# A change to a kernel

A Trainium2 kernel in raw Bass. Each change is traced through the code before it is run; then its result is given, and at the end why.

## The inputs

From the reference program:

~~~python
kernel_name = 'mk_dlrm_tower_d1_rec_r8_547c8e'
~~~

The reference program's inputs, by name, type and shape:

~~~text
r_bottom_output: float32 [512, 128]
ids: int32 [512, 26]
tbl_0: float32 [125000, 128]
tbl_1: float32 [1000, 128]
tbl_2: float32 [1000, 128]
tbl_3: float32 [12500, 128]
tbl_4: float32 [1000, 128]
tbl_5: float32 [12500, 128]
tbl_6: float32 [12500, 128]
tbl_7: float32 [12500, 128]
tbl_8: float32 [1250, 128]
tbl_9: float32 [12500, 128]
tbl_10: float32 [12500, 128]
tbl_11: float32 [12500, 128]
tbl_12: float32 [1250, 128]
tbl_13: float32 [1250, 128]
tbl_14: float32 [12500, 128]
tbl_15: float32 [1250, 128]
tbl_16: float32 [1000, 128]
tbl_17: float32 [1000, 128]
tbl_18: float32 [1000, 128]
tbl_19: float32 [1250, 128]
tbl_20: float32 [1000, 128]
tbl_21: float32 [1000, 128]
tbl_22: float32 [1250, 128]
tbl_23: float32 [1250, 128]
tbl_24: float32 [1000, 128]
tbl_25: float32 [1000, 128]
W_top1: float32 [479, 512]
b_top1: float32 [512]
W_top2: float32 [512, 256]
b_top2: float32 [256]
W_top3: float32 [256, 1]
~~~

## The kernel

This version passes the check below.

~~~python
from contextlib import ExitStack
import concourse.bass as bass
from concourse import mybir
F32 = mybir.dt.float32
F32R = mybir.dt.float32r
I32 = mybir.dt.int32
ALU = mybir.AluOpType
ACT = mybir.ActivationFunctionType
B = 512
D = 128
TABLES = 26
NF = TABLES + 1
LANES = 128
TILES = B // LANES
Q = 4
QP = 32
FP = 28
U = LANES // Q
LOOKED_UP = [1, 2, 4, 8, 16, 17, 12, 18, 20, 13, 21, 24, 15, 25]
LONG = [8, 12, 13, 15]
NL = len(LOOKED_UP)
GATHERED = [i for i in range(TABLES) if i not in LOOKED_UP]
NG = len(GATHERED)
SLOTS = [0] + [i + 1 for i in GATHERED + LOOKED_UP]
GROUP = 4
GROUPS = [range(a, min(a + GROUP, NG + 1)) for a in range(1, NG + 1, GROUP)]
TURNS = len(GROUPS)
KP = 125
KCS = (8, 10)
MAX_KC = max(KCS)
MAX_HALF = MAX_KC // 2
SPREAD = 112
DELTAS = NF // 2
ZG = 9
ZC = NF // ZG
ZK = ZG * DELTAS
H1, H2 = 512, 256
M1, M2 = H1 // 128, H2 // 128
UNIT = 16
UNITS = U // UNIT
STEPS = 4
STEP = U // STEPS
BANKS = 2
GPS = 3
TOP = 3
LOOK = 4
WARM_UP = 3
WARM_ON = 4
OH_RING = 4
HL_RING = 2
RAW_RING = 3
ID_RING = 4
def slot_of(j):
    return 1 + NG + j
def chunks(j):
    return KCS[1] if LOOKED_UP[j] in LONG else KCS[0]
def row_column(j, c):
    return (KCS[0] if LOOKED_UP[j] in LONG else 0) + c
def work_order():
    order = []
    behind = {1: (0, 0), 3: (0, 1), 4: (0, 2), 6: (1, 0), 7: (1, 1), 9: (1, 2), 10: (2, 0), 12: (2, 1), 13: (2, 2)}
    order += [("compare", 0, 0)]
    for j in range(NL):
        if j + 1 < NL:
            order.append(("compare", j + 1, 0))
        order.append(("look", j, 0))
        if j in behind:
            order.append(("turn", *behind[j]))
    order += [("bottom", 0, 0), ("bottom", 0, 1),
              ("gram", 0, 0), ("turn", 3, 0), ("gram", 0, 1), ("bottom", 1, 0), ("gram", 0, 2), ("turn", 3, 1), ("gram", 0, 3),
              ("gram", 1, 0), ("turn", 3, 2), ("gram", 1, 1), ("pairs", 0, 0), ("gram", 1, 2),
              ("l1", 0, 0), ("l1", 0, 1), ("gram", 1, 3), ("l1", 0, 2), ("l1", 0, 3), ("bottom", 1, 1),
              ("gram", 2, 0), ("l2", 0, 0), ("gram", 2, 1), ("l2", 0, 1), ("pairs", 1, 0), ("bottom", 2, 0),
              ("gram", 2, 2), ("l1", 1, 0), ("l1", 1, 1), ("gram", 2, 3), ("l1", 1, 2), ("l1", 1, 3), ("bottom", 2, 1),
              ("gram", 3, 0), ("l2", 1, 0), ("gram", 3, 1), ("pairs", 2, 0), ("l2", 1, 1), ("l3", 0, 0),
              ("gram", 3, 2), ("l1", 2, 0), ("l1", 2, 1), ("gram", 3, 3), ("l1", 2, 2), ("l1", 2, 3),
              ("bottom", 3, 0), ("bottom", 3, 1), ("l3", 1, 0), ("l2", 2, 0), ("l2", 2, 1), ("pairs", 3, 0),
              ("l3", 2, 0), ("l1", 3, 0), ("l1", 3, 1), ("l1", 3, 2), ("l1", 3, 3), ("l2", 3, 0), ("l2", 3, 1),
              ("l3", 3, 0)]
    return order
ORDER = work_order()
USES = [s for s in ORDER if s[0] in ("turn", "pairs", "l2", "l3")]
def bank(step, i, part=0):
    return USES.index((step, i, part)) % BANKS
def gram_bank(t, unit):
    return (UNITS * t + unit) % GPS
def top_bank(n):
    return GPS + n % TOP
def paired(j):
    return j % 2 == 1
def turn_count(t, g):
    return TURNS * t + g + 1
def tower(nc, bottom, ids, ids_t, tables, w1, b1, w2, b2, w3, out):
    ctx = ExitStack()
    with ctx:
        def sb(name, shape, dt=F32):
            return ctx.enter_context(nc.sbuf_tensor(name, shape, dt))
        def sem(name):
            return ctx.enter_context(nc.semaphore(name))
        with (nc.sbuf_tensor("far", [KP, 2, B], F32) as far, nc.sbuf_tensor("first_i", [1, B], I32) as first_i,
              nc.sbuf_tensor("first_f", [1, B], F32R) as first_f, nc.sbuf_tensor("ones", [1, 128], F32R) as ones):
            pass
        gram = sb("gram", [128, 2, NF, U])
        pairs = sb("pairs", [128, NF - 1 + DELTAS, QP])
        ids_sb = sb("ids_sb", [128, TILES * TABLES], I32)
        bot = sb("bot", [128, B])
        rows = sb("rows", [128, TILES, NG, D])
        emb = sb("emb", [128, TILES, LANES, FP])
        z = sb("z", [128, NF * DELTAS])
        zt = sb("zt", [ZK, 2, ZC, LANES])
        h1 = sb("h1", [128, 2, M1, LANES])
        h2 = sb("h2", [128, 2, M2, LANES])
        y = sb("y", [1, B])
        raw = sb("raw", [KP, RAW_RING, MAX_KC * D])
        hi = sb("hi", [KP, HL_RING, MAX_KC * D], F32R)
        lo = sb("lo", [KP, HL_RING, MAX_KC * D], F32R)
        ids_b = sb("ids_b", [128, ID_RING, B], I32)
        onehot = sb("onehot", [KP, OH_RING, MAX_HALF, B], F32R)
        row_i = sb("row_i", [KP, sum(KCS)], I32)
        row_f = sb("row_f", [KP, sum(KCS)])
        scrap = sb("scrap", [KP, 1])
        neg_row = sb("neg_row", [KP, sum(KCS)])
        ident = sb("ident", [128, 128])
        w1z = sb("w1z", [ZK, ZC, H1])
        w1b = sb("w1b", [128, H1])
        w2_sb = sb("w2_sb", [128, M1, H2])
        w3_sb = sb("w3_sb", [128, M2])
        b1_sb = sb("b1_sb", [128, M1])
        b2_sb = sb("b2_sb", [128, M2])
        ring = ctx.enter_context(nc.psum_tensor("ring", [128, BANKS, 512], F32))
        acc = ctx.enter_context(nc.psum_tensor("acc", [128, GPS + TOP, 512], F32))
        ids_in = sem("ids_in")
        bot_in = sem("bot_in")
        w_in = sem("w_in")
        first_raw_in = sem("first_raw_in")
        raw_in = [sem(f"raw_in{k}") for k in range(RAW_RING)]
        idb_in = [sem(f"idb_in{k}") for k in range(ID_RING)]
        rows_in = [[sem(f"rows_in{t}_{g}") for g in range(TURNS)] for t in range(TILES)]
        out_done = sem("out_done")
        ident_set = sem("ident_set")
        ones_set = sem("ones_set")
        row_set = sem("row_set")
        row_ready = sem("row_ready")
        hi_ready = sem("hi_ready")
        lo_ready = sem("lo_ready")
        first_in = sem("first_in")
        first_ready = sem("first_ready")
        ids_spread = sem("ids_spread")
        far_ready = sem("far_ready")
        oh_dve = sem("oh_dve")
        oh_act = sem("oh_act")
        oh_used = sem("oh_used")
        turned = sem("turned")
        emb_look = sem("emb_look")
        emb_bot = sem("emb_bot")
        emb_turned = sem("emb_turned")
        gram_done = sem("gram_done")
        cut_act = sem("cut_act")
        cut_dve = sem("cut_dve")
        pairs_ready = sem("pairs_ready")
        z_ready = sem("z_ready")
        pairs_done = sem("pairs_done")
        zt_ready = sem("zt_ready")
        l1_done = sem("l1_done")
        h1_ready = sem("h1_ready")
        l2_done = sem("l2_done")
        h2_act = sem("h2_act")
        h2_dve = sem("h2_dve")
        l3_done = sem("l3_done")
        y_ready = sem("y_ready")
        block = ctx.enter_context(nc.Block())
        @block.sync
        def _(sp):
            def load_ids(j):
                if j >= ID_RING:
                    sp.wait_ge(oh_dve, 2 * (j - ID_RING + 1))
                    if j > ID_RING:
                        sp.wait_ge(far_ready, j - ID_RING + 1)
                sp.dma_start(ids_b[:, j % ID_RING, :],
                             ids_t[j:j + 1, :].broadcast_to([128, B])).then_inc(idb_in[j % ID_RING], 16)
            def load_rows(j, c0, c1, landed):
                table = tables[LOOKED_UP[j]].rearrange("(p k) d -> p (k d)", k=chunks(j))
                for p0, p1 in ((0, SPREAD), (SPREAD, KP)):
                    sp.dma_start(raw[p0:p1, j % RAW_RING, c0 * D:c1 * D],
                                 table[p0:p1, c0 * D:c1 * D]).then_inc(landed, 16)
            sp.dma_start(first_i[:], ids_t[0:1, :]).then_inc(first_in, 16)
            load_rows(0, 0, chunks(0) // 2, first_raw_in)
            load_ids(0)
            load_rows(0, chunks(0) // 2, chunks(0), raw_in[0])
            for j in range(1, NL):
                load_ids(j)
                if j >= RAW_RING:
                    sp.wait_ge(lo_ready, 2 * (j - RAW_RING + 1))
                load_rows(j, 0, chunks(j), raw_in[j % RAW_RING])
                if j == NL // 2 - 2:
                    sp.dma_start(bot[:], bottom).then_inc(bot_in, 16)
            sp.dma_start(w1z[:], w1[0:ZC * ZK, :].rearrange("(c k) n -> k c n", c=ZC)).then_inc(w_in, 16)
            sp.dma_start(w1b[:], w1[ZC * ZK:, :]).then_inc(w_in, 16)
            sp.dma_start(w2_sb[:], w2.rearrange("(c k) n -> k c n", c=M1)).then_inc(w_in, 16)
            sp.dma_start(w3_sb[:], w3).then_inc(w_in, 16)
            sp.dma_start(b1_sb[:], b1).then_inc(w_in, 16)
            sp.dma_start(b2_sb[:], b2).then_inc(w_in, 16)
            for t in range(TILES):
                sp.wait_ge(y_ready, t + 1)
                sp.dma_start(out[t * LANES:(t + 1) * LANES, :].rearrange("b o -> o b"),
                             y[:, t * LANES:(t + 1) * LANES]).then_inc(out_done, 16)
            sp.wait_ge(out_done, 16 * TILES)
        @block.gpsimd
        def _(pool):
            for a, n in ((0, KCS[0]), (KCS[0], KCS[1])):
                nc.gpsimd.iota(row_i[:, a:a + n], pattern=[[1, n]], base=0, channel_multiplier=n).then_inc(row_set, 1)
            pool.wait_ge(ones_set, 1)
            nc.gpsimd.affine_select(out=ident[:], in_=ident[:], compare_op=ALU.is_equal, fill=0.0, base=0,
                                    pattern=[[-1, 128]], channel_multiplier=1).then_inc(ident_set, 1)
            pool.wait_ge(ids_in, 16)
            for t in range(TILES):
                for g, slots in enumerate(GROUPS):
                    for slot in slots:
                        table = GATHERED[slot - 1]
                        col = t * TABLES + table
                        nc.gpsimd.indirect_dma_start(
                            out=rows[:, t, slot - 1, :], out_offset=None, in_=tables[table],
                            in_offset=bass.IndirectOffsetOnAxis(ap=ids_sb[:, col:col + 1], axis=0),
                        ).then_inc(rows_in[t][g], 16)
        @block.scalar
        def _(act):
            def split(j, half=0):
                if j >= HL_RING:
                    act.wait_ge(oh_used, 2 * (j - HL_RING + 1))
                if j == 0:
                    each = chunks(0) // 2 * D
                    act.wait_ge(raw_in[0] if half else first_raw_in, 32)
                    part = slice(half * each, (half + 1) * each)
                    nc.scalar.copy(hi[:, 0, part], raw[:, 0, part]).then_inc(hi_ready, 1)
                    return
                act.wait_ge(raw_in[j % RAW_RING], 32 * (j // RAW_RING + 1))
                nc.scalar.copy(hi[:, j % HL_RING, 0:chunks(j) * D], raw[:, j % RAW_RING, 0:chunks(j) * D]
                               ).then_inc(hi_ready, 2)
            act.dma_start(ids_sb[:], ids).then_inc(ids_in, 16)
            act.wait_ge(row_ready, 2)
            nc.scalar.activation(scrap[:], neg_row[:, 0:1], ACT.Abs)
            for step, t, part in ORDER:
                if step == "compare":
                    if t == 0:
                        split(0, 0)
                        act.wait_ge(ids_spread, 2)
                    else:
                        act.wait_ge(idb_in[t % ID_RING], 16 * (t // ID_RING + 1))
                    if t >= 2:
                        act.wait_ge(oh_act, t - 1)
                    c = row_column(t, 0)
                    of = ids_b[0:KP, t % ID_RING, :] if t else acc[0:KP, LOOK + 1, :]
                    nc.scalar.activation(far[:, t % 2, :], of, ACT.Abs, bias=neg_row[:, c:c + 1]).then_inc(far_ready, 1)
                    if 0 < t < HL_RING:
                        split(t)
                    act.wait_ge(far_ready, t + 1)
                    n = 2 * t
                    if n >= OH_RING:
                        act.wait_ge(oh_used, n - OH_RING + 1)
                    nc.scalar.activation(onehot[:, n % OH_RING, 0, :], far[:, t % 2, :], ACT.Relu,
                                         bias=1.0, scale=-1.0).then_inc(oh_act, 1)
                    if t == 0:
                        split(0, 1)
                elif step == "look":
                    if t + HL_RING < NL:
                        split(t + HL_RING)
                    first, n = (t - 1, 2) if paired(t) else (t, 1)
                    if paired(t) or t == NL - 1:
                        act.wait_ge(oh_used, 2 * (t + 1))
                        b = first % LOOK
                        nc.scalar.copy(emb[:, :, :, slot_of(first):slot_of(first) + n],
                                       acc[:, b:b + n, :].rearrange("d j (t p) -> d t p j", t=TILES)
                                       ).then_inc(emb_look, n)
                    if t == NL // 2:
                        act.wait_ge(bot_in, 16)
                        nc.scalar.copy(emb[:, :, :, 0].rearrange("d t (u q) -> d t q u", q=Q),
                                       bot[:].rearrange("d (t q u) -> d t q u", t=TILES, q=Q)).then_inc(emb_bot, 1)
                elif step == "turn":
                    act.wait_ge(turned, turn_count(t, part))
                    b = bank(step, t, part)
                    slots = GROUPS[part]
                    n = len(slots)
                    nc.scalar.copy(emb[:, t, :, slots[0]:slots[0] + n],
                                   ring[:, b, 0:n * LANES].rearrange("d (p f) -> d p f", f=n)
                                   ).then_inc(emb_turned, 1)
                elif step == "gram":
                    if part != STEPS // UNITS - 1:
                        continue
                    if t >= 2:
                        act.wait_ge(pairs_ready, 2 * (t - 1))
                    act.wait_ge(gram_done, t * UNITS + 1)
                    nc.scalar.copy(gram[:, t % 2, :, 0:UNIT].rearrange("p g u -> p u g"),
                                   acc[:, gram_bank(t, 0), 0:UNIT * NF].rearrange("p (u g) -> p u g", g=NF)
                                   ).then_inc(cut_act, 1)
                elif step == "pairs":
                    if t >= 2:
                        act.wait_ge(l1_done, 2 * (t - 1))
                    act.wait_ge(pairs_done, t + 1)
                    b = bank(step, t)
                    nc.scalar.copy(zt[:, t % 2, :, :], ring[0:ZK, b, 0:ZC * LANES].rearrange("k (c p) -> k c p", c=ZC)
                                   ).then_inc(zt_ready, 1)
                elif step == "l1":
                    if t == 0:
                        act.wait_ge(w_in, 16 * 6)
                    if t >= 2:
                        act.wait_ge(l2_done, M2 * (t - 1))
                    half, m = divmod(part, M1 // 2)
                    if m == 0:
                        continue
                    act.wait_ge(l1_done, 2 * t + half + 1)
                    for n in range(M1 // 2):
                        m = M1 // 2 * half + n
                        nc.scalar.activation(h1[:, t % 2, m, :], acc[:, top_bank(2 * t + half), n * LANES:(n + 1) * LANES],
                                             ACT.Relu, bias=b1_sb[:, m:m + 1]).then_inc(h1_ready, 1)
                elif step == "l2":
                    if t >= 2:
                        act.wait_ge(l3_done, t - 1)
                    if t == TILES - 1 and part == 1:
                        continue
                    b = bank(step, t, part)
                    act.wait_ge(l2_done, M2 * t + part + 1)
                    nc.scalar.activation(h2[:, t % 2, part, :], ring[:, b, 0:LANES], ACT.Relu,
                                         bias=b2_sb[:, part:part + 1]).then_inc(h2_act, 1)
                elif step == "l3":
                    b = bank(step, t)
                    act.wait_ge(l3_done, t + 1)
                    nc.scalar.copy(y[0:1, t * LANES:(t + 1) * LANES], ring[0:1, b, 0:LANES]).then_inc(y_ready, 1)
        @block.vector
        def _(dve):
            nc.vector.memset(ident[:], 1.0).then_inc(ones_set, 1)
            nc.vector.memset(ones[:].bitcast(F32), 1.0).then_inc(first_ready, 1)
            dve.wait_ge(row_set, 2)
            nc.vector.tensor_copy(row_f[:], row_i[:]).then_inc(row_ready, 1)
            nc.vector.tensor_scalar(neg_row[:], row_i[:], -1.0, None, ALU.mult).then_inc(row_ready, 1)
            dve.wait_ge(first_in, 16)
            nc.vector.tensor_copy(first_f[:], first_i[:]).then_inc(first_ready, 1)
            dve.wait_ge(row_ready, 2)
            def rest(t, start, end, halves):
                dve.wait_ge(hi_ready, 2 if end == chunks(t) * D and t == 0 else 2 * t + halves)
                if t >= HL_RING:
                    dve.wait_ge(oh_used, 2 * (t - HL_RING + 1))
                nc.vector.tensor_tensor(lo[:, t % HL_RING, start:end], raw[:, t % RAW_RING, start:end],
                                        hi[:, t % HL_RING, start:end].bitcast(F32),
                                        ALU.subtract).then_inc(lo_ready, halves)
            for step, t, part in ORDER:
                if step == "compare":
                    if t == 0:
                        dve.wait_ge(ids_spread, 1)
                    else:
                        dve.wait_ge(idb_in[t % ID_RING], 16 * (t // ID_RING + 1))
                    for half in range(2):
                        n = 2 * t + half
                        if n >= OH_RING:
                            dve.wait_ge(oh_used, n - OH_RING + 1)
                        if n == 1:
                            dve.wait_ge(idb_in[0], 16)
                        of = ids_b[0:KP, t % ID_RING, :] if n else acc[0:KP, LOOK, :]
                        for k in range(1 - half, chunks(t) // 2):
                            c = row_column(t, half * chunks(t) // 2 + k)
                            ins = nc.vector.tensor_scalar(onehot[:, n % OH_RING, k, :], of, row_f[:, c:c + 1], None,
                                                          ALU.is_equal)
                        ins.then_inc(oh_dve, 1)
                        if t == 0:
                            rest(0, half * chunks(0) // 2 * D, (half + 1) * chunks(0) // 2 * D, 1)
                        elif half == 0:
                            rest(t, 0, chunks(t) * D, 2)
                elif step == "gram":
                    if part != STEPS - 1:
                        continue
                    if t >= 2:
                        dve.wait_ge(pairs_ready, 2 * (t - 1))
                    dve.wait_ge(gram_done, t * UNITS + 2)
                    nc.vector.tensor_copy(gram[:, t % 2, :, UNIT:2 * UNIT].rearrange("p g u -> p u g"),
                                          acc[:, gram_bank(t, 1), 0:UNIT * NF].rearrange("p (u g) -> p u g", g=NF)
                                          ).then_inc(cut_dve, 1)
                    dve.wait_ge(cut_dve, t + 1)
                    dve.wait_ge(cut_act, t + 1)
                    if t:
                        dve.wait_ge(z_ready, t)
                    nc.vector.transpose(pairs[:, 0:NF - 1, :], gram[:, t % 2, 1:NF, :]).then_inc(pairs_ready, 1)
                    nc.vector.transpose(pairs[:, NF - 1:, :], gram[:, t % 2, 0:DELTAS, :]).then_inc(pairs_ready, 1)
                    dve.wait_ge(pairs_ready, 2 * (t + 1))
                    if t:
                        dve.wait_ge(pairs_done, t)
                    start = pairs[:, 0, 0:1]
                    picked = bass.AP(start.tensor, start.offset, [list(start.ap[0]), [QP + 1, NF], [QP, DELTAS]])
                    nc.vector.tensor_copy(z[:].rearrange("p (g e) -> p g e", g=NF), picked).then_inc(z_ready, 1)
                elif step == "l2" and (t, part) == (TILES - 1, 1):
                    dve.wait_ge(w_in, 16 * 6)
                    dve.wait_ge(l3_done, t - 1)
                    b = bank(step, t, 1)
                    dve.wait_ge(l2_done, M2 * t + 2)
                    nc.vector.tensor_scalar(h2[:, t % 2, 1, :], ring[:, b, 0:LANES],
                                            b2_sb[:, 1:2], 0.0, ALU.add, ALU.max).then_inc(h2_dve, 1)
        @block.tensor
        def _(pe):
            def wait_emptied(step, t, part=0):
                n = USES.index((step, t, part))
                if n < BANKS:
                    return
                was, i, g = USES[n - BANKS]
                if was == "turn":
                    pe.wait_ge(emb_turned, turn_count(i, g))
                elif was == "pairs":
                    pe.wait_ge(zt_ready, i + 1)
                elif was == "l2":
                    pe.wait_ge(h2_act, M2 * i + g + 1)
                elif was == "l3":
                    pe.wait_ge(y_ready, i + 1)
            def warm(count):
                for n in range(count):
                    nc.tensor.matmul(acc[:, 0, 0:LANES], ident[:], ident[:], start=True, stop=True)
            pe.wait_ge(ident_set, 1)
            warm(WARM_UP)
            for step, t, part in ORDER:
                b = bank(step, t, part) if step in ("turn", "pairs", "l2", "l3") else None
                if step == "compare":
                    if t > 0:
                        continue
                    pe.wait_ge(first_ready, 2)
                    for n in range(2):
                        nc.tensor.matmul(acc[:, LOOK + n, :], ones[:], first_f[:], start=True, stop=True
                                         ).then_inc(ids_spread, 1)
                    warm(WARM_ON)
                elif step == "look":
                    if t >= LOOK:
                        pe.wait_ge(emb_look, (t - LOOK) // 2 * 2 + 2)
                    for half in range(2):
                        n = 2 * t + half
                        pe.wait_ge(oh_dve, n + 1)
                        pe.wait_ge(hi_ready, n + 1)
                        for part_of in (hi, lo):
                            if part_of is lo:
                                pe.wait_ge(lo_ready, n + 1)
                            each = chunks(t) // 2
                            for i in range(each):
                                k = i if half else (i + 1) % each
                                c = each * half + k
                                if part_of is hi and c == 0:
                                    pe.wait_ge(oh_act, t + 1)
                                mm = nc.tensor.matmul(acc[:, t % LOOK, :], part_of[:, t % HL_RING, c * D:(c + 1) * D],
                                                      onehot[:, n % OH_RING, k, :],
                                                      start=(half == 0 and i == 0 and part_of is hi),
                                                      stop=(half == 1 and i == each - 1 and part_of is lo))
                        mm.then_inc(oh_used, 1)
                elif step == "turn":
                    wait_emptied(step, t, part)
                    slots = GROUPS[part]
                    pe.wait_ge(rows_in[t][part], 16 * len(slots))
                    turn = ring[:, b, 0:len(slots) * LANES].rearrange("d (p f) -> d p f", f=len(slots))
                    for n, slot in enumerate(slots):
                        mm = nc.tensor.transpose(turn[:, :, n], rows[:, t, slot - 1, :],
                                                 ident[:])
                    mm.then_inc(turned, 1)
                elif step == "gram":
                    unit, rest = divmod(part, STEPS // UNITS)
                    if part == 0:
                        if t == 0:
                            pe.wait_ge(emb_bot, 1)
                            pe.wait_ge(emb_look, NL)
                        pe.wait_ge(emb_turned, turn_count(t, TURNS - 1))
                    n = UNITS * t + unit
                    if n >= GPS and rest == 0:
                        i, half = divmod(n - GPS, UNITS)
                        pe.wait_ge(cut_dve if half else cut_act, i + 1)
                    for k in range(rest * STEP, (rest + 1) * STEP):
                        for q in range(Q):
                            one = emb[:, t, Q * (UNIT * unit + k) + q, 0:NF]
                            mm = nc.tensor.matmul(acc[QP * q:QP * q + NF, gram_bank(t, unit), k * NF:(k + 1) * NF],
                                                  one, one, start=True, stop=True)
                    if rest == STEPS // UNITS - 1:
                        mm.then_inc(gram_done, 1)
                elif step == "pairs":
                    wait_emptied(step, t)
                    pe.wait_ge(z_ready, t + 1)
                    for c in range(ZC):
                        mm = nc.tensor.transpose(ring[0:ZK, b, c * LANES:(c + 1) * LANES],
                                                 z[:, c * ZK:(c + 1) * ZK], ident[:])
                    mm.then_inc(pairs_done, 1)
                elif step == "bottom":
                    if t == 0 and part == 0:
                        pe.wait_ge(w_in, 16 * 6)
                        pe.wait_ge(emb_look, NL // LOOK * LOOK)
                    n = 2 * t + part
                    if n >= TOP:
                        pe.wait_ge(h1_ready, M1 // 2 * (n - TOP + 1))
                    for m in range(M1 // 2):
                        c = M1 // 2 * part + m
                        nc.tensor.matmul(acc[:, top_bank(n), m * LANES:(m + 1) * LANES], w1b[:, c * 128:(c + 1) * 128],
                                         bot[:, t * LANES:(t + 1) * LANES], start=(m == 0), stop=False)
                elif step == "l1":
                    half, m = divmod(part, M1 // 2)
                    if part == 0:
                        pe.wait_ge(zt_ready, t + 1)
                    for c in range(ZC):
                        mm = nc.tensor.matmul(acc[:, top_bank(2 * t + half), m * LANES:(m + 1) * LANES],
                                              w1z[:, c, part * 128:(part + 1) * 128], zt[:, t % 2, c, :],
                                              start=False, stop=(m == M1 // 2 - 1 and c == ZC - 1))
                    if part % 2:
                        mm.then_inc(l1_done, 1)
                elif step == "l2":
                    wait_emptied(step, t, part)
                    for k in range(M1):
                        if part == 0:
                            pe.wait_ge(h1_ready, M1 * t + k + 1)
                        mm = nc.tensor.matmul(ring[:, b, 0:LANES], w2_sb[:, k, part * 128:(part + 1) * 128],
                                              h1[:, t % 2, k, :], start=(k == 0), stop=(k == M1 - 1))
                    mm.then_inc(l2_done, 1)
                elif step == "l3":
                    wait_emptied(step, t)
                    for k in range(M2):
                        if t == TILES - 1 and k == 1:
                            pe.wait_ge(h2_dve, 1)
                        else:
                            pe.wait_ge(h2_act, M2 * t + k + 1)
                        mm = nc.tensor.matmul(ring[0:1, b, 0:LANES], w3_sb[:, k:k + 1], h2[:, t % 2, k, :],
                                              start=(k == 0), stop=(k == M2 - 1))
                    mm.then_inc(l3_done, 1)
def pair_rows():
    rows = []
    for g in range(NF):
        for delta in range(1, DELTAS + 1):
            i, j = sorted((SLOTS[g], SLOTS[(g + delta) % NF]))
            rows.append(i * (2 * NF - i - 1) // 2 + j - i - 1)
    return rows
def kernel(**inputs):
    import numpy as np
    import concourse.bacc as bacc
    from concourse.bass_utils import run_bass_kernel_spmd
    nc = bacc.Bacc("TRN2", target_bir_lowering=False, num_devices=1)
    arrays = {}
    def given(name, array):
        array = np.ascontiguousarray(array)
        arrays[name] = array
        return nc.dram_tensor(name, array.shape, mybir.dt.from_np(array.dtype), kind="ExternalInput").ap()
    w1 = np.asarray(inputs["W_top1"])
    order = pair_rows() + list(range(NF * DELTAS, w1.shape[0]))
    ids = np.asarray(inputs["ids"]).reshape(TILES, Q, U, TABLES).transpose(0, 2, 1, 3).reshape(TILES, LANES, TABLES)
    bottom_d = given("bottom_t", np.asarray(inputs["r_bottom_output"]).T)
    ids_d = given("ids", ids.transpose(1, 0, 2).reshape(LANES, TILES * TABLES))
    ids_t_d = given("ids_t", ids.reshape(B, TABLES).T[LOOKED_UP])
    tables_d = [given(f"tbl_{i}", inputs[f"tbl_{i}"]) for i in range(TABLES)]
    w1_d = given("w1", w1[order])
    b1_d = given("b1", np.asarray(inputs["b_top1"]).reshape(M1, 128).T)
    w2_d = given("w2", inputs["W_top2"])
    b2_d = given("b2", np.asarray(inputs["b_top2"]).reshape(M2, 128).T)
    w3_d = given("w3", np.asarray(inputs["W_top3"]).reshape(M2, 128).T)
    out_d = nc.dram_tensor("out", (B, 1), F32, kind="ExternalOutput").ap()
    tower(nc, bottom_d, ids_d, ids_t_d, tables_d, w1_d, b1_d, w2_d, b2_d, w3_d, out_d)
    return run_bass_kernel_spmd(nc, [arrays], core_ids=[0]).results[0]["out"]
~~~

## The check

Each version is built for the chip and then run in the instruction-level simulator with its race detector on. The run must end, and the outputs must be finite and agree with the reference within bounds. A version can fail by a data race, a semaphore race, a deadlock, NaN or inf, wrong values, a read of memory that it has not written, or a refusal by the build. The simulator fills memory that was never written with NaN and refuses most reads of bytes that still belong to an earlier tile. The race detector takes semaphore waits and drains, with what follows from them, as order. Queue order serves between TensorE's matmuls and transposes, except in the row-tile case below; on another engine it does not order a compute instruction's write after an earlier compute instruction's read, whatever the distance. It also counts as data races, when nothing orders them, two engines on one PSUM bank and 32-partition quadrant, reads included; two matmuls from different row tiles of one tiling mode into one bank and quadrant; and two Pool instructions in which different Q7 cores both read or both write the same 16 partitions, the cores being counted from each operand's start partition. A wait on an engine's compute instruction covers its earlier compute instructions. Most reads of SBUF or PSUM bytes last written under another tensor's name are refused, padding included.

## Change 1, to the kernel above

~~~diff
--- before.py
+++ after.py
@@ -50,10 +50,15 @@
 HL_RING = 2
 RAW_RING = 3
 ID_RING = 4
+FAR_RING = 3
 def slot_of(j):
     return 1 + NG + j
 def chunks(j):
     return KCS[1] if LOOKED_UP[j] in LONG else KCS[0]
+def by_act(j):
+    return j == 0 or LOOKED_UP[j] in LONG
+def act_made(j):
+    return sum(by_act(i) for i in range(j + 1))
 def row_column(j, c):
     return (KCS[0] if LOOKED_UP[j] in LONG else 0) + c
 def work_order():
@@ -97,11 +102,14 @@
             return ctx.enter_context(nc.sbuf_tensor(name, shape, dt))
         def sem(name):
             return ctx.enter_context(nc.semaphore(name))
-        with (nc.sbuf_tensor("far", [KP, 2, B], F32) as far, nc.sbuf_tensor("first_i", [1, B], I32) as first_i,
-              nc.sbuf_tensor("first_f", [1, B], F32R) as first_f, nc.sbuf_tensor("ones", [1, 128], F32R) as ones):
+        with (nc.sbuf_tensor("far", [KP, FAR_RING, B], F32) as far,
+              nc.sbuf_tensor("away", [KP, B], F32) as away,
+              nc.sbuf_tensor("first_i", [1, B], I32) as first_i,
+              nc.sbuf_tensor("ones", [1, 128], F32R) as ones):
             pass
         gram = sb("gram", [128, 2, NF, U])
         pairs = sb("pairs", [128, NF - 1 + DELTAS, QP])
+        first_f = sb("first_f", [1, B], F32R)
         ids_sb = sb("ids_sb", [128, TILES * TABLES], I32)
         bot = sb("bot", [128, B])
         rows = sb("rows", [128, TILES, NG, D])
@@ -147,6 +155,7 @@
         first_ready = sem("first_ready")
         ids_spread = sem("ids_spread")
         far_ready = sem("far_ready")
+        away_ready = sem("away_ready")
         oh_dve = sem("oh_dve")
         oh_act = sem("oh_act")
         oh_used = sem("oh_used")
@@ -173,9 +182,10 @@
         def _(sp):
             def load_ids(j):
                 if j >= ID_RING:
-                    sp.wait_ge(oh_dve, 2 * (j - ID_RING + 1))
-                    if j > ID_RING:
-                        sp.wait_ge(far_ready, j - ID_RING + 1)
+                    if j == ID_RING:
+                        sp.wait_ge(oh_dve, 2)
+                    else:
+                        sp.wait_ge(far_ready, j - ID_RING)
                 sp.dma_start(ids_b[:, j % ID_RING, :],
                              ids_t[j:j + 1, :].broadcast_to([128, B])).then_inc(idb_in[j % ID_RING], 16)
             def load_rows(j, c0, c1, landed):
@@ -236,6 +246,13 @@
                 act.wait_ge(raw_in[j % RAW_RING], 32 * (j // RAW_RING + 1))
                 nc.scalar.copy(hi[:, j % HL_RING, 0:chunks(j) * D], raw[:, j % RAW_RING, 0:chunks(j) * D]
                                ).then_inc(hi_ready, 2)
+            def difference(j):
+                act.wait_ge(idb_in[j % ID_RING], 16 * (j // ID_RING + 1))
+                if j > FAR_RING:
+                    act.wait_ge(oh_dve, 2 * (j - FAR_RING + 1))
+                c = row_column(j, 0)
+                nc.scalar.activation(far[:, j % FAR_RING, :], ids_b[0:KP, j % ID_RING, :], ACT.Identity,
+                                     bias=neg_row[:, c:c + 1]).then_inc(far_ready, 1)
             act.dma_start(ids_sb[:], ids).then_inc(ids_in, 16)
             act.wait_ge(row_ready, 2)
             nc.scalar.activation(scrap[:], neg_row[:, 0:1], ACT.Abs)
@@ -244,23 +261,28 @@
                     if t == 0:
                         split(0, 0)
                         act.wait_ge(ids_spread, 2)
-                    else:
-                        act.wait_ge(idb_in[t % ID_RING], 16 * (t // ID_RING + 1))
-                    if t >= 2:
-                        act.wait_ge(oh_act, t - 1)
-                    c = row_column(t, 0)
-                    of = ids_b[0:KP, t % ID_RING, :] if t else acc[0:KP, LOOK + 1, :]
-                    nc.scalar.activation(far[:, t % 2, :], of, ACT.Abs, bias=neg_row[:, c:c + 1]).then_inc(far_ready, 1)
-                    if 0 < t < HL_RING:
+                    elif t < HL_RING:
                         split(t)
-                    act.wait_ge(far_ready, t + 1)
-                    n = 2 * t
-                    if n >= OH_RING:
-                        act.wait_ge(oh_used, n - OH_RING + 1)
-                    nc.scalar.activation(onehot[:, n % OH_RING, 0, :], far[:, t % 2, :], ACT.Relu,
-                                         bias=1.0, scale=-1.0).then_inc(oh_act, 1)
+                    if by_act(t):
+                        if t:
+                            act.wait_ge(oh_act, act_made(t - 1))
+                        c = row_column(t, 0)
+                        if t:
+                            act.wait_ge(far_ready, t)
+                            nc.scalar.activation(away[:], far[:, t % FAR_RING, :], ACT.Abs).then_inc(away_ready, 1)
+                        else:
+                            nc.scalar.activation(away[:], acc[0:KP, LOOK + 1, :], ACT.Abs, bias=neg_row[:, c:c + 1]
+                                                 ).then_inc(away_ready, 1)
+                        act.wait_ge(away_ready, act_made(t))
+                        n = 2 * t
+                        if n >= OH_RING:
+                            act.wait_ge(oh_used, n - OH_RING + 1)
+                        nc.scalar.activation(onehot[:, n % OH_RING, 0, :], away[:], ACT.Relu,
+                                             bias=1.0, scale=-1.0).then_inc(oh_act, 1)
                     if t == 0:
                         split(0, 1)
+                    if t + 1 < NL:
+                        difference(t + 1)
                 elif step == "look":
                     if t + HL_RING < NL:
                         split(t + HL_RING)
@@ -347,18 +369,18 @@
                     if t == 0:
                         dve.wait_ge(ids_spread, 1)
                     else:
-                        dve.wait_ge(idb_in[t % ID_RING], 16 * (t // ID_RING + 1))
+                        dve.wait_ge(far_ready, t)
                     for half in range(2):
                         n = 2 * t + half
                         if n >= OH_RING:
                             dve.wait_ge(oh_used, n - OH_RING + 1)
                         if n == 1:
                             dve.wait_ge(idb_in[0], 16)
-                        of = ids_b[0:KP, t % ID_RING, :] if n else acc[0:KP, LOOK, :]
-                        for k in range(1 - half, chunks(t) // 2):
-                            c = row_column(t, half * chunks(t) // 2 + k)
-                            ins = nc.vector.tensor_scalar(onehot[:, n % OH_RING, k, :], of, row_f[:, c:c + 1], None,
-                                                          ALU.is_equal)
+                        of = far[:, t % FAR_RING, :] if t else ids_b[0:KP, 0, :] if half else acc[0:KP, LOOK, :]
+                        for k in range(1 if by_act(t) and half == 0 else 0, chunks(t) // 2):
+                            c = half * chunks(t) // 2 + k
+                            number = float(c) if t else row_f[:, row_column(0, c):row_column(0, c) + 1]
+                            ins = nc.vector.tensor_scalar(onehot[:, n % OH_RING, k, :], of, number, None, ALU.is_equal)
                         ins.then_inc(oh_dve, 1)
                         if t == 0:
                             rest(0, half * chunks(0) // 2 * D, (half + 1) * chunks(0) // 2 * D, 1)
@@ -434,10 +456,10 @@
                                 pe.wait_ge(lo_ready, n + 1)
                             each = chunks(t) // 2
                             for i in range(each):
-                                k = i if half else (i + 1) % each
+                                k = (i + 1) % each if half == 0 and by_act(t) else i
                                 c = each * half + k
-                                if part_of is hi and c == 0:
-                                    pe.wait_ge(oh_act, t + 1)
+                                if part_of is hi and c == 0 and by_act(t):
+                                    pe.wait_ge(oh_act, act_made(t))
                                 mm = nc.tensor.matmul(acc[:, t % LOOK, :], part_of[:, t % HL_RING, c * D:(c + 1) * D],
                                                       onehot[:, n % OH_RING, k, :],
                                                       start=(half == 0 and i == 0 and part_of is hi),
~~~

### Trace

1. Hunks in order.
- Constants: `FAR_RING = 3`, helpers `by_act`, `act_made`.
- Allocation: `far` grows from 2 to 3 slots, `away` [KP, B] is new, `first_f` moves out of the freed group and behind `pairs`.
- New semaphore `away_ready`.
- SP `load_ids`: waits become `oh_dve` 2 at j=4 and `far_ready` j-4 afterwards.
- ACT: new `difference(j)` writes `far[j % 3]` and increments `far_ready`. Compare runs Abs into `away`, then Relu into `onehot` chunk 0, only if `by_act(t)`.
- DVE compare: waits on `far_ready`, reads `far`, compares against `float(c)`, and makes chunk 0 too when ACT does not.
- PE look: chunk order and the `oh_act` wait depend on `by_act`.

2. Which j does ACT make? `LONG` is 8, 12, 13, 15, at j = 3, 6, 9, 12, so `by_act` holds for 0, 3, 6, 9, 12. `act_made` gives 1 for j=0..2, 2 for 3..5, 3 for 6..8, 4 for 9..11 and 5 for 12, 13. ACT increments `oh_act` and `away_ready` once at each of those five, so the counts agree.

3. Space, bytes per partition: gram 6912, pairs 4992, first_f 2048, ids_sb 416, bot 2048, rows 24576, emb 57344, z 1404, zt 3072, h1 4096, h2 2048, y 2048, raw 15360, hi and lo 20480, ids_b 8192, onehot 40960, the row group 220, ident 512, w1z 6144, w1b 2048, w2 4096, small ones 32. The sum is 209048, and roughly 170 more with padding. The Trainium skill's SBUF page gives about 208 KiB usable, 212992. It fits.

4. What lies under the freed group? far 0..6144, away 6144..8192, first_i 8192..10240, ones 10240..10752. gram covers 0..6912 and pairs 6912..11904, so nothing of the group reaches `first_f` or `ids_sb`. The early DMA into `ids_sb` and the DVE copy into `first_f` are clear of it.

5. Can gram or pairs be written while DVE or ACT still uses far or away? The first gram write on ACT waits `gram_done` 1. PE reaches gram only after look 13, which waited `oh_dve` 28, covering every DVE read of `far`. Look 12 waited `oh_act` 5, covering the last read of `away`. The last `far` write, difference(13), precedes DVE compare 13 by `far_ready` 13. The DVE writes wait `gram_done` as well, so same-engine write-after-read has a semaphore path. PE's read of `ones` and DVE's read of `first_i` also lie before it. Reads of gram and pairs follow complete writes of all 128 partitions, so no stale name is read.

6. `far` slot reuse. difference(1), (2), (3) write slots 1, 2, 0, none used before since t=0 has no `far`. difference(4) writes slot 1 after `oh_dve` 2*(4-3+1)=4: compare 1 is complete. difference(8) waits 12, compare 5 complete. difference(13) waits 22, compare 10 complete. Does ACT's own Abs read get covered? For j=6 the slot held 3; ACT at compare 3 waited `away_ready` 2 before going on, which closes it.

7. `away` reuse and read-after-write. At t=3: `oh_act` 1 says the Relu of t=0 has read `away`; `far_ready` 3 says difference(3) landed; Abs; `away_ready` 2; Relu. At t=12: `oh_act` 4, `far_ready` 12, `away_ready` 5. Ordered on ACT by semaphores, not by queue position.

8. `ids_b` reuse. Slot 0's first reader is DVE half 1 of t=0, and load 4 waits `oh_dve` 2. After that the only reader of ids j is difference(j). load_ids(5) waits `far_ready` 1, load_ids(13) waits 9. Since `far_ready` no longer counts t=0, value j-4 is exactly difference(j-4). Could an `idb_in` wait be met by a later DMA? DVE waits `idb_in[0]` at 16 before `oh_dve` 2, and load 4 comes after; difference(j) waits before `far_ready` j, and load j+4 comes after. Each wait has one meaning.

9. `onehot` slots. For n=4 (t=2) DVE writes k=0..3 after `oh_used` 1. For n=6 (t=3) DVE writes k=1..4 and ACT k=0, both after `oh_used` 3. That slot was last used at n=2, where DVE wrote k=0; look 1 half 0 had consumed it. For n=8, slot 0, DVE writes k=0 after `oh_used` 5; PE had waited `oh_act` 1 for ACT's old write. WAW is covered in both directions.

10. PE look. For t=1, k=i: 0..3, start at i=0 of hi, stop at the last of lo; `oh_dve` 3 covers k=0. For t=3, each=5, k runs 1,2,3,4,0 and `oh_act` 2 is awaited at k=0. Every chunk appears once in hi and once in lo, with one start.

11. Values. `neg_row` at `row_column(j,0)` is -8p for short tables, -10p for long ones (second iota has base 0, multiplier 10). far = id - n*p, and the row is n*p + c, so far == c is right; for half 1, c starts at 4 or 5. These are integers exact in fp32. For by_act, Relu(1-|far|) is 1 only at far=0, chunk 0. At t=0 DVE keeps `row_f` against the raw ids. Is Identity with a [P,1] bias legal over int32? The ScalarE page gives func(scale*in+bias) with pointer bias and lists identity with a 1 ULP budget; the old Abs already read int32 here. A `float(c)` immediate on VectorE takes the same form as the -1.0 multiply.

12. Deadlock? ACT at compare t runs difference(t+1), needing `idb_in` of t+1 and DVE compare t-2. SP issues load_ids(t+1) after load_rows(t), which waits `lo_ready` 2(t-2), rest(t-3). Compare t-2 on DVE needs `far_ready` t-2 (issued at ACT compare t-3), split(t-2) (ACT look t-4) and `oh_used` 2t-6 (PE look t-4). All are earlier on ACT. PE look t-4 needs `oh_act` from compare t-4 and an `emb_look` from before. At t=3: difference(4) needs `oh_dve` 4, load 4 needs `oh_dve` 2. At t=12: difference(13) needs `oh_dve` 22 and load 13 needs `far_ready` 9. No cycle.

13. PSUM: ACT reads bank 5 and DVE bank 4 at t=0, after `ids_spread` 2 and 1. PE writes those banks again in bottom, long after `oh_act` 1 and `oh_dve` 1. No shared bank is added.

14. Weighing: no fault was found. The riskiest new access is DVE reading `far` while ACT refills the ring; `act.wait_ge(oh_dve, 2 * (j - FAR_RING + 1))` closes it, with the overlay closed through `oh_dve` 28 and `gram_done`. A small risk remains in builder rules on the Identity activation. The forecast is a pass.

Verdict before the run: it passes the check (chance of passing: 90 in 100).

### Result

The version passed the check.

## Why change 1 passed

A near version failed with a data race:

~~~text
RaceCondition: Single-core race (core 0)
WRITE(ones) without proper synchronization with prior op WRITE(ids_sb) that updates ids_in to 16, but this WRITE only waited on ids_in >= 0. The prior op is SDMA packets on HWDGE queue of Activation (qActDynamicHW) engines 0,1,2,3,4,5,6,7,8,9,10,11,12,13,14,15 (#0 on engine 0).
Prior Instruction I-287 : ACT DMACopy out=[dt.int32@ids_sb_set:[[104, 128], [1, 104]]] in=[dt.int32@ids_set:[[104, 128], [1, 104]]] queue=qActDynamicHW mode=Copy oob_is_err=True cce_op=AluOpType.bypass single_packet=False ant_dge_precooked=True  update:S[ids_in]+=16
[cut]
~~~

From that version to this one:

~~~diff
--- before.py
+++ after.py
@@ -106,8 +106,9 @@
               nc.sbuf_tensor("away", [KP, B], F32) as away,
               nc.sbuf_tensor("first_i", [1, B], I32) as first_i,
-              nc.sbuf_tensor("first_f", [1, B], F32R) as first_f, nc.sbuf_tensor("ones", [1, 128], F32R) as ones):
+              nc.sbuf_tensor("ones", [1, 128], F32R) as ones):
             pass
         gram = sb("gram", [128, 2, NF, U])
         pairs = sb("pairs", [128, NF - 1 + DELTAS, QP])
+        first_f = sb("first_f", [1, B], F32R)
         ids_sb = sb("ids_sb", [128, TILES * TABLES], I32)
         bot = sb("bot", [128, B])
~~~

The easiest place to break was the temporary group, whose bytes are handed out again. Here `far` takes 6144 bytes per partition, `away` 2048, `first_i` 2048 and `ones` 512, ending at 10752. `gram` (6912) and `pairs` (4992) run to 11904, so they cover the whole group. Their first writes come only after `gram_done`, behind PE's looks and their `oh_dve` and `oh_act` waits.

The near version kept `first_f` (2048) in the group. `ones` then lay at 12288..12800, while `ids_sb` followed `pairs` at 11904..12320. They share 32 bytes on partition 0. The Activation queue's DMA into `ids_sb` and the DVE memset of `ones` are both early, and no wait joins them: the message names that pair, with `ids_in >= 0`. Moving `first_f` behind `pairs` shortens the group by 2048 bytes, which keeps it under `pairs`.

The kernel before the change had the same overlay, but its group ended at 8704, also below 11904. The deciding rule, that overlapping writes by a DMA and by another engine need a semaphore order, comes from the message; the addresses follow from the code's allocation order. The longer `far` ring holds because `act.wait_ge(oh_dve, 2 * (j - FAR_RING + 1))` covers DVE's reads of the old slot.

The trace in hindsight. The forecast was right. Step 4 decided it: the group ends at 10752, short of 11904, so neither `first_f` nor `ids_sb` is reached, and step 5 orders the later writes of `gram` and `pairs`. The ring waits in steps 6 to 8 recount correctly, as does the 209048-byte sum in step 3; its "roughly 170 more with padding" fits rounding each tensor up to 32 bytes (168), a rule that is not printed here, and it does not matter against about 208 KiB. The pass settles the doubt in step 14 about builder rules on Identity with an int32 input and a pointer bias, for the build and simulator; a chip run is not run.

To carry over. When a buffer is added to a group that is freed and overlaid, add up the group's end in bytes and compare it with the start of the first later tensor that is written early: `ids_sb` by DMA in the near version, `first_f` by DVE in this one, both at 11904.
